# Sharing the first layer's scaling among three engines, and a transposed, shorter ending for the last block of the second layer

A Trainium2 kernel in raw Bass, reviewed for correctness before it was run.

## The reference

~~~python
import numpy as np
import jax
import jax.numpy as jnp
def _softmax(x, axis=-1):
    return jax.nn.softmax(x, axis=axis)
def _gelu(x):
    return jax.nn.gelu(x, approximate=True)
def _silu(x):
    return jax.nn.silu(x)
def _sigmoid(x):
    return jax.nn.sigmoid(x)
def _layernorm(x, axis=-1, eps=1e-05):
    m = jnp.mean(x, axis=axis, keepdims=True)
    v = jnp.var(x, axis=axis, keepdims=True)
    return (x - m) / jnp.sqrt(v + eps)
def _scatter_add(tgt, idx, src, axis=0):
    return tgt.at[idx].add(src)
def _segment_sum(src, seg, n):
    return jax.ops.segment_sum(src, seg, n)
kernel_name = 'mk_gnn_preln_d1_gnn_r8_5a9f36'
def setup_inputs(seed: int=0):
    np.random.seed(seed)
    _w = jnp.asarray
    def _rec_inputs():
        import jax
        import jax.numpy as jnp
        _gk = jax.random.key(seed)
        x = -0.000202 + 1 * jax.random.normal(jax.random.fold_in(_gk, 1), (6250, 64), jnp.float32)
        src = jax.random.randint(jax.random.fold_in(_gk, 2), (200000,), 0, 6250, jnp.int32)
        dst = jax.random.randint(jax.random.fold_in(_gk, 3), (200000,), 0, 6250, jnp.int32)
        _o = jnp.argsort(dst, stable=True)
        src = src[_o]
        dst = dst[_o]
        return (x, src, dst)
    x, src, dst = _rec_inputs()
    def _L0_gnn_setup():
        import jax, jax.numpy as jnp
        import numpy as np
        N_NODES = 12500
        N_EDGES = 200000
        D = 64
        def _ngcf_conv(x, W1, W2, src, dst, n_nodes):
            ones = jnp.ones(src.shape[0], dtype=x.dtype)
            deg_out = jnp.clip(jax.ops.segment_sum(ones, src, num_segments=n_nodes), 1.0)
            deg_in = jnp.clip(jax.ops.segment_sum(ones, dst, num_segments=n_nodes), 1.0)
            norm = jax.lax.rsqrt(deg_out[src] * deg_in[dst])
            h_src = x[src]
            h_dst = x[dst]
            msg = (h_src @ W1 + h_src * h_dst @ W2) * norm[:, None]
            agg = jax.ops.segment_sum(msg, dst, num_segments=n_nodes)
            return x @ W1 + agg
        key = jax.random.key(seed)
        ks = jax.random.split(key, 8)
        s = 1.0 / np.sqrt(D)
        return {'x': jax.random.normal(ks[0], (N_NODES, D), dtype=jnp.float32), 'edge_src': jax.random.randint(ks[1], (N_EDGES,), 0, N_NODES, dtype=jnp.int32), 'edge_dst': jax.random.randint(ks[2], (N_EDGES,), 0, N_NODES, dtype=jnp.int32), 'W1_1': jax.random.normal(ks[3], (D, D), dtype=jnp.float32) * s, 'W2_1': jax.random.normal(ks[4], (D, D), dtype=jnp.float32) * s, 'W1_2': jax.random.normal(ks[5], (D, D), dtype=jnp.float32) * s, 'W2_2': jax.random.normal(ks[6], (D, D), dtype=jnp.float32) * s}
    _L0_gnn_all = _L0_gnn_setup()
    _L0_gnn_in = {k: v for k, v in _L0_gnn_all.items() if k in ('W1_1', 'W2_1', 'W1_2', 'W2_2')}
    del _L0_gnn_all
    return {'x': x, 'src': src, 'dst': dst, 'L0_gnn_W1_1': _L0_gnn_in['W1_1'], 'L0_gnn_W2_1': _L0_gnn_in['W2_1'], 'L0_gnn_W1_2': _L0_gnn_in['W1_2'], 'L0_gnn_W2_2': _L0_gnn_in['W2_2']}
def reference(x, src, dst, L0_gnn_W1_1, L0_gnn_W2_1, L0_gnn_W1_2, L0_gnn_W2_2):
    import jax
    import jax.numpy as jnp
    def _L0_gnn_ref(x, edge_src, edge_dst, W1_1, W2_1, W1_2, W2_2):
        import jax, jax.numpy as jnp
        import numpy as np
        N_NODES = 12500
        N_EDGES = 200000
        D = 64
        def _ngcf_conv(x, W1, W2, src, dst, n_nodes):
            ones = jnp.ones(src.shape[0], dtype=x.dtype)
            deg_out = jnp.clip(jax.ops.segment_sum(ones, src, num_segments=n_nodes), 1.0)
            deg_in = jnp.clip(jax.ops.segment_sum(ones, dst, num_segments=n_nodes), 1.0)
            norm = jax.lax.rsqrt(deg_out[src] * deg_in[dst])
            h_src = x[src]
            h_dst = x[dst]
            msg = (h_src @ W1 + h_src * h_dst @ W2) * norm[:, None]
            agg = jax.ops.segment_sum(msg, dst, num_segments=n_nodes)
            return x @ W1 + agg
        n = x.shape[0]
        h = _ngcf_conv(x, W1_1, W2_1, edge_src, edge_dst, n)
        h = jax.nn.relu(h)
        h = _ngcf_conv(h, W1_2, W2_2, edge_src, edge_dst, n)
        return h
    h = jnp.maximum(_layernorm(x, axis=-1), 0.0)
    x = x + _L0_gnn_ref(h, src, dst, L0_gnn_W1_1, L0_gnn_W2_1, L0_gnn_W1_2, L0_gnn_W2_2)
    return x
_drawn_inputs = setup_inputs
def setup_inputs(seed=0):
    import zlib
    import numpy as np
    out = dict(_drawn_inputs(seed))
    spreads = {}
    factors = {}
    for name, (base, spread) in spreads.items():
        noise = np.random.default_rng([zlib.crc32(name.encode()), seed]).standard_normal(out[name].shape)
        drawn = base * np.exp(spread * noise) if base else spread * noise
        out[name] = jnp.asarray(drawn.astype(out[name].dtype))
    for name, factor in factors.items():
        out[name] = (out[name] * factor).astype(out[name].dtype)
    return out
~~~

## The kernel before

This version passed the check below.

Parts that the change does not touch are left out, as marked.

~~~python
from contextlib import ExitStack
import concourse.bass as bass
from concourse import mybir
from concourse.alu_op_type import AluOpType as ALU
FP32 = mybir.dt.float32
BF16 = mybir.dt.bfloat16
FP16 = mybir.dt.float16
FP8 = mybir.dt.float8e4
FP8E5 = mybir.dt.float8e5
I32 = mybir.dt.int32
U32 = mybir.dt.uint32
I16 = mybir.dt.int16
U16 = mybir.dt.uint16
ACT = mybir.ActivationFunctionType
AX = mybir.AxisListType
NODES, D, EDGES = 6250, 64, 200000
P, Q = 125, 50
BLOCKS = 49
WORDS = 16
PERWORD = 8
GROUPS = BLOCKS * WORDS
TILES, ROWS = 7, 112
PER_TILE = BLOCKS // TILES
SPAN = 320
WIDE = 384
STEPS = WIDE // 128
BSTEPS = WORDS * STEPS
LSTEPS = WORDS * 5 // 2
ULOWS = LSTEPS // 2
GRAIN = 16
ROWLEN = 1600
SROWS = EDGES // ROWLEN
SAMPLES = ROWLEN // GRAIN
WINDOW = SAMPLES + 1
LASTBEGIN = (EDGES - SPAN) // GRAIN
LOS_RING = 3
HOT_RING = 4
SLOTS = 18
FULL = 65535.0
EARLY_TILES = 4
EPS = 1e-5
UNIT = 2.0 ** -9
EDGE_UNIT = 2.0 ** -13
BOTH = 1.0 + 0x3C / 1024.0
SC0 = 2.0 ** 12
PITCH = 130
PIECE = 7
HALF = 8 * (Q - 1)
COLS = HALF + Q - 1
UNITS = 2 * BLOCKS
USTEPS = BSTEPS // 2
UPT = 2 * PER_TILE
KEYLEN = BLOCKS * LSTEPS * 2
STACKLEN = 2 * PER_TILE * WIDE
MID = 24
LNQ = 10
EARLY = 26
LATE = 43
# ... lines 59 to 75 left out
def gnn(nc, x, src, dst, w1_1, w2_1, w1_2, w2_2, out):
    weights = (w1_1, w2_1, w1_2, w2_2)
    with ExitStack() as ctx:
        flag = ctx.enter_context(nc.sbuf_tensor("flag", [1, 1], I32))
# ... lines 80 to 85 left out
def fast_path(nc, c, x, src, dst, weights, out, flag):
    def sb(name, shape, dt):
        return c.enter_context(nc.sbuf_tensor(name, shape, dt))
    def ps(name, shape, dt=FP32):
        return c.enter_context(nc.psum_tensor(name, shape, dt))
    def sem(name):
        return c.enter_context(nc.semaphore(name))
    ptab = nc.dram_tensor("p_table", [PER_TILE * WORDS // 2, 5, 2, 128], BF16, kind="Internal").ap()
    rtab = nc.dram_tensor("rows_table", [ROWS, 3, WIDE], FP16, kind="Internal").ap()
# ... lines 95 to 185 left out
    own = halves[:].unsqueeze(2).to_broadcast([ROWS, 2, 64])
    work_f = work[:].bitcast(FP32)
    s_hi = [work_f[:, i * D:(i + 1) * D] for i in range(2)]
    s_sum = [work_f[:, (2 + i) * D:(3 + i) * D] for i in range(2)]
    g1 = [work_f[:, (4 + i) * D:(5 + i) * D] for i in range(2)]
    pair = [work_f[:, (6 + 2 * i) * D:(8 + 2 * i) * D].rearrange("p (k f) -> p k f", k=2) for i in range(2)]
    halves_t = [work[:, (10 + 2 * i) * D:(12 + 2 * i) * D].bitcast(FP16).rearrange("p (k f) -> p k f", k=2) for i in range(2)]
    hist_of = hist[:].bitcast(U16).rearrange("p (q i) -> p q i", i=2)
    rdi_h = spread[:, 0]
    w0_scaled = words_late[:, 1024:1024 + D]
    pair_t = [work_f[:, (10 + 2 * i) * D:(12 + 2 * i) * D] for i in range(2)]
    slab = [ps(f"slab{i}", [128, 512]) for i in range(2)]
    diff = [ps(f"diff{i}", [128, 2, 512]) for i in range(2)]
    turn_t = ps("turn_t", [128, 512])
    iota_bank = ps("iota_bank", [128, 512])
    bound_ps = turn_t[:, 3 * 128:3 * 128 + D]
    windows = [diff[1][0:ROWS, 1, 0:WINDOW].unsqueeze(1),
               slab[1][0:ROWS, 0:5 * WINDOW].rearrange("p (t e) -> p t e", e=WINDOW),
               iota_bank[0:ROWS, 64:64 + WINDOW].unsqueeze(1)]
    iota_pairs = iota_bank[:, 0:64]
    iota_ps = iota_pairs.bitcast(BF16)
    acc = [diff[0][:, 0], diff[0][:, 1], iota_bank]
    turn_z = [diff[1][:, i] for i in range(2)]
    t_ps = [turn_t, slab[0]]
    sum_ps = slab[1]
    dst_in = sem("dst_in")
    consts = sem("consts")
    samples_ready = sem("samples_ready")
    rows_numbered = sem("rows_numbered")
    prev_set = sem("prev_set")
    prev_in = sem("prev_in")
    w_in = sem("w_in")
    x_zeroed = sem("x_zeroed")
    x_in = sem("x_in")
    chosen_ready = sem("chosen_ready")
# ... lines 221 to 256 left out
    stats_ready = sem("stats_ready")
    normed = sem("normed")
    h_ready = sem("h_ready")
    deg_ready = sem("deg_ready")
    deg_rooted = sem("deg_rooted")
    rdo_kept = sem("rdo_kept")
    deg_summed = sem("deg_summed")
    rdo_ready = sem("rdo_ready")
    scaled_ready = sem("scaled_ready")
    hi0_ready = sem("hi0_ready")
    parts0_ready = sem("parts0_ready")
    tile_ready = sem("tile_ready")
    acc_ready = sem("acc_ready")
    hi_saved = sem("hi_saved")
    s_ready = sem("s_ready")
    clip_ready = sem("clip_ready")
    root_ready = sem("root_ready")
    pair_ready = sem("pair_ready")
    t_ready = sem("t_ready")
# ... lines 276 to 282 left out
    z_ready = sem("z_ready")
    z_used = sem("z_used")
    g1_ready = sem("g1_ready")
    hi1_ready = sem("hi1_ready")
    parts1_ready = sem("parts1_ready")
    totals_ready = sem("totals_ready")
    totals_summed = sem("totals_summed")
    largest_taken = sem("largest_taken")
    y_ready = sem("y_ready")
    y_out = sem("y_out")
    POSITIONS = 2 * BLOCKS
    BEGIN = {t: UPT * (t - 1) - 8 for t in range(2, TILES)}
    DECODE = {u0 + after: (t, step) for t, u0 in BEGIN.items() for step, after in enumerate((0, 1, 2, 8, 9))}
    WEIGH_BESIDE = {u0 // 2 + 5: t for t, u0 in BEGIN.items()}
    FETCH_AFTER = {u0 - 6 + 2 * k: (t, k) for t, u0 in BEGIN.items() for k in range(2)}
    FIRST_SCALE, BOUND, SECOND_SCALE = 3, 6, 5
    STATS_BESIDE = [b for b in range(9, 34) if b not in WEIGH_BESIDE][:17]
    PER_BLOCK = 3
    MOMENTS = {58: 0, 59: 1, 60: 2}
    STD_AFTER, STD_BESIDE = 63, 34
    APPLY = 72
    NORM = {APPLY + i: (i % 2, i // 2) for i in range(2 * (BLOCKS // PIECE))}
    PIECES = ((0, 3), (3, 7), (7, 14), (14, 21), (21, 28), (28, 35), (35, 42), (42, 49))
    TOGETHER = 3
    SAVE_BESIDE = {3: UNITS - 2, 5: UNITS - 1}
    UNPACK_BESIDE = {b: (i // 4, i % 4) for i, b in enumerate((30, 31, 32, 33, *range(37, 45)))}
    def home(n):
        return n if n < 2 else (3, 4, 2)[n % 3]
    TURNS = {3: {20: 0, 32: 1}, 4: {18: 2}, 5: {8: 3, 44: 4}, 6: {30: 5},
             BLOCKS + 1: {}, BLOCKS + 2: {6: BLOCKS, 40: BLOCKS + 1}, BLOCKS + 3: {30: BLOCKS + 2}}
    WEIGHS = {3: {44: 0}, 4: {8: 1, 40: 2}, 5: {24: 3}, 6: {10: 4, 45: 5},
              BLOCKS + 1: {}, BLOCKS + 2: {18: BLOCKS}, BLOCKS + 3: {6: BLOCKS + 1, 45: BLOCKS + 2}}
    AHEAD = 26
    def bank(n):
        return slab[1] if n == TOGETHER else acc[n % 3]
    LARGEST_BESIDE = {BLOCKS + 3: (1, 2), BLOCKS + 4: (3, 4), BLOCKS + 5: (5, 6), **{BLOCKS + b - 1: (b,) for b in range(7, BLOCKS - 2)},
                      POSITIONS - 3: (BLOCKS - 2, BLOCKS - 1)}
    STORES = ((0, 16), (16, 32), (32, 42), (42, 48), (48, 49))
# ... lines 321 to 328 left out
    with nc.Block() as block:
        @block.sync
        def _(sp):
            def load_x():
                sp.wait_ge(x_zeroed, 1)
                for s in range(4):
                    for b0, b1 in ((0, BLOCKS - 1), (BLOCKS - 1, BLOCKS)):
                        part, n = node_rows(x, s, b0, b1)
                        sp.dma_start(x_sb[32 * s:32 * s + n, b0:b1], part).then_inc(x_in, 16)
            sp.dma_start(dst_i[0:120], dst_main[0:120]).then_inc(dst_in, 16)
            sp.dma_start(dst_i[120:SROWS], dst_main[120:SROWS]).then_inc(dst_in, 16)
            sp.wait_ge(dst_in, 32)
            for layer in range(2):
                for k in range(2):
                    sp.dma_start(wt[k * D:(k + 1) * D, layer], weights[2 * layer + k]).then_inc(w_in, 16)
            sp.wait_ge(stack_zeroed, 1)
            sp.wait_ge(rows_0_ready, 1)
# ... lines 346 to 384 left out
                if t == 1:
                    sp.wait_ge(stack_zeroed, 2)
                else:
                    sp.wait_ge(diff_ready, STEPS * PER_TILE * (t - 1))
                for k in range(3):
                    sp.dma_start(stack[32 * k:32 * k + 16, t % 2],
                                 rtab[:, k].rearrange("(j i) e -> i j e", j=PER_TILE)).then_inc(stack_in, 16)
                if t == 1:
                    load_x()
            for b0, b1 in STORES:
                sp.wait_ge(y_ready, b1)
                for s in range(4):
                    part, n = node_rows(out, s, b0, b1)
                    sp.dma_start(part, x_sb[32 * s:32 * s + n, b0:b1]).then_inc(y_out, 16)
            sp.wait_ge(y_out, 16 * 4 * len(STORES))
            sp.wait_ge(w_in, 64)
        @block.gpsimd
        def _(pool):
            nc.gpsimd.memset(prev_i[0:1], -1).then_inc(prev_set, 1)
            nc.gpsimd.memset(row_0[:], 0).then_inc(row_0_set, 1)
            nc.gpsimd.iota(samples[:, SAMPLES:WINDOW], [[0, 1]], base=0, channel_multiplier=SAMPLES,
                           allow_small_or_imprecise_dtypes=True).then_inc(rows_numbered, 1)
            nc.gpsimd.iota(first, [[PERWORD, GROUPS]], base=0, channel_multiplier=0,
                           allow_small_or_imprecise_dtypes=True).then_inc(consts, 1)
            nc.gpsimd.iota(group0[:], [[PERWORD * ROWS, TILES]], base=0, channel_multiplier=PERWORD,
                           allow_small_or_imprecise_dtypes=True).then_inc(consts, 1)
            nc.gpsimd.iota(iota_p[:], [[1, 4], [4, 32]], base=0, channel_multiplier=0,
                           allow_small_or_imprecise_dtypes=True).then_inc(consts, 1)
            nc.gpsimd.iota(of_v[:, 1], [[1, Q - 1]], base=-MID, channel_multiplier=0,
                           allow_small_or_imprecise_dtypes=True).then_inc(consts, 1)
            nc.gpsimd.iota(part_i[:], [[0, 1]], base=0, channel_multiplier=1).then_inc(consts, 1)
            nc.gpsimd.iota(odd_i[:], [[0, 1]], base=0, channel_multiplier=1).then_inc(consts, 1)
            nc.gpsimd.iota(word_no[:], [[1, WORDS]], base=0, channel_multiplier=0,
                           allow_small_or_imprecise_dtypes=True).then_inc(consts, 1)
            nc.gpsimd.memset(identb[:], 0.0).then_inc(consts, 1)
            nc.gpsimd.memset(ident[:], 0.0).then_inc(consts, 1)
            pool.wait_ge(consts, 9)
            nc.gpsimd.affine_select(out=identb[:], in_=identb[:], compare_op=ALU.not_equal, fill=1.0,
# ... lines 423 to 425 left out
            def fetch(t, k):
                nc.gpsimd.indirect_dma_start(
                    out=fine[t][:, k], out_offset=None, in_=(src_rows, dst_rows)[k],
                    in_offset=bass.IndirectOffsetOnAxis(ap=begin_i[:, t:t + 1], axis=0)).then_inc(fine_in[t][k], 16)
            def add_degrees(b):
                pool.wait_ge(slab_saved, 2 * b + 2)
# ... lines 432 to 478 left out
            nc.gpsimd.indirect_dma_start(
                out=fine[1][0:GRAIN, 0], out_offset=None, in_=src_rows,
                in_offset=bass.IndirectOffsetOnAxis(ap=row_0[:, 0:1], axis=0)).then_inc(tried, 16)
            pool.wait_ge(consts, 11)
            pool.wait_ge(begin_ready, 1)
# ... lines 484 to 496 left out
            pool.wait_ge(consts, 15)
            nc.gpsimd.memset(x_sb[:, BLOCKS - 1:BLOCKS], 0.0).then_inc(x_zeroed, 1)
            for u in range(UNITS):
                if u % 2 == 1 and u // 2 < BLOCKS - 1:
# ... lines 501 to 511 left out
            def product(n):
# ... lines 513 to 518 left out
                else:
                    pool.wait_ge(z_used, min(n - BLOCKS + 1, BLOCKS))
                nc.gpsimd.tensor_tensor(out=pair[a][:, 1], in0=s_sum[a], in1=h[:, b], op=ALU.mult).then_inc(product_ready, 1)
            def factors(b):
                pool.wait_ge(rdi_ready, b + 1)
                nc.gpsimd.tensor_tensor(out=rdi_rdo[:, b:b + 1], in0=rdi[:, b:b + 1], in1=rdo[:, b:b + 1],
                                        op=ALU.mult).then_inc(g_scale, 1)
                nc.gpsimd.tensor_scalar(rdi_h[:, b:b + 1], rdi[:, b:b + 1], unscale1[:, 0:1], UNIT, ALU.mult,
                                        ALU.mult).then_inc(h_scale, 1)
            def low_part(b):
                pool.wait_ge(hi1_ready, b + 1)
                nc.gpsimd.tensor_tensor(out=parts1[:, b, D:2 * D], in0=g1[b % 2], in1=parts1[:, b, 0:D],
                                        op=ALU.subtract).then_inc(parts1_ready, 1)
            pool.wait_ge(rdo_kept, 1)
            for n in range(POSITIONS):
                if n == BLOCKS:
                    low_part(n - 1)
                product(n)
                if n < BLOCKS:
                    factors(n)
                if 2 <= n < 5:
                    low_part(n - 2)
                if 4 <= n < BLOCKS:
                    low_part(n - 1)
        @block.vector
        def _(dve):
# ... lines 545 to 581 left out
            def bound_begin(t0, t1):
                nc.vector.tensor_scalar(begin_i[:, t0:t1], begin[:, t0:t1], float(LASTBEGIN), 0.0, ALU.min,
                                        ALU.max).then_inc(begin_ready, 1)
            def find_first_begin():
                dve.wait_ge(window_ready, 1)
# ... lines 587 to 670 left out
            def unpack(n, fields=range(4)):
                if n >= 5:
                    dve.wait_ge(acc_ready, n - 2)
                if n < BLOCKS:
                    dve.wait_ge(slab_saved, 2 * n + 2)
# ... lines 676 to 685 left out
                if 3 in fields:
                    ins.then_inc(tile_ready, 1)
            find_first_begin()
            choose_rows(ROWS, GROUPS)
# ... lines 690 to 714 left out
            dve.wait_ge(slab_ready, UNITS - 1)
            nc.vector.tensor_tensor(out=degrees, in0=rdo[:], in1=slab[0][:, 0:Q - 1], op=ALU.add).then_inc(deg_summed, 1)
            dve.wait_ge(deg_summed, 2)
            dve.wait_ge(slab_ready, UNITS)
            nc.vector.tensor_tensor(out=degrees, in0=degrees, in1=slab[1][:, 0:Q - 1], op=ALU.add).then_inc(deg_summed, 1)
            dve.wait_ge(deg_summed, 3)
            nc.vector.tensor_scalar(rdo[:], degrees, 1.0, None, ALU.max).then_inc(deg_ready, 1)
            nc.vector.memset(parts0[:, :, 128:129], 1.0 / UNIT)
            dve.wait_ge(deg_rooted, 1)
            nc.vector.reciprocal(rdo_sc0[:], rdo[:]).then_inc(rdo_ready, 1)
            dve.wait_ge(rdo_ready, 1)
            dve.wait_ge(normed, BLOCKS // PIECE)
            def scaled_piece(i):
                qs = slice(*PIECES[i])
                nc.vector.tensor_tensor(out=scaled[:, qs], in0=h[:, qs],
                                        in1=rdo_sc0[:, qs].unsqueeze(2).to_broadcast([128, qs.stop - qs.start, D]),
                                        op=ALU.mult).then_inc(scaled_ready, 1)
            def low_piece(i):
                qs = slice(*PIECES[i])
                dve.wait_ge(hi0_ready, i + 1)
                nc.vector.scalar_tensor_tensor(parts0[:, qs, D:2 * D], scaled[:, qs], 0.0, parts0[:, qs, 0:D],
                                               ALU.max, ALU.subtract).then_inc(parts0_ready, 1)
            scaled_piece(0)
            for i in range(1, len(PIECES)):
                scaled_piece(i)
                low_piece(i - 1)
            low_piece(len(PIECES) - 1)
            nc.vector.tensor_scalar(rdo[:], rdo_sc0[:], 1.0 / SC0, None, ALU.mult).then_inc(rdo_kept, 1)
            dve.wait_ge(rdo_kept, 1)
            def sums(n):
                b, a = n % BLOCKS, n % 2
                unscale = 1.0 / (SC0 * UNIT) if n < BLOCKS else unscale1[:, 0:1]
                dve.wait_ge(hi_saved, n + 1)
                if n < BLOCKS:
                    dve.wait_ge(root_ready, n + 1)
                    dve.wait_ge(h_ready, n + 1)
# ... lines 751 to 755 left out
                if n < BLOCKS:
                    nc.vector.tensor_scalar(root[:, b:b + 1], root_in[:, b:b + 1], 1.0, None,
                                            ALU.max).then_inc(clip_ready, 1)
                    dve.wait_ge(clip_ready, n + 1)
                dve.wait_ge(s_ready, n + 1)
# ... lines 761 to 769 left out
            def finish(n):
                b, a = n % BLOCKS, n % 2
                dve.wait_ge(z_ready, n + 1)
                if n < BLOCKS:
                    dve.wait_ge(g_scale, n + 1)
                    if n >= 2:
                        dve.wait_ge(parts1_ready, n - 1)
                    nc.vector.tensor_scalar(g1[a], turn_z[a][:, 0:D], rdi_rdo[:, b:b + 1], 0.0,
                                            ALU.mult, ALU.max).then_inc(g1_ready, 1)
                else:
                    nc.vector.scalar_tensor_tensor(x_sb[:, b], turn_z[a][:, 0:D], rdi[:, b:b + 1], x_sb[:, b],
                                                   ALU.mult, ALU.add).then_inc(y_ready, 1)
            dve.wait_ge(los_ready, BLOCKS)
            dve.wait_ge(diff_ready, UNITS * STEPS // 2)
# ... lines 784 to 798 left out
            nc.vector.tensor_reduce(out=totals[:, 0:1], in_=degrees, axis=AX.X, op=ALU.add)
            unpack(6)
            low_turned(3)
            for n in range(TOGETHER + 1, POSITIONS + 1):
                finish(n - 1)
                if n == BLOCKS:
                    dve.wait_ge(root_ready, BLOCKS)
                    nc.vector.tensor_reduce(out=totals[:, 1:2], in_=deg_in[:], axis=AX.X,
                                            op=ALU.add).then_inc(totals_ready, 1)
                if n < POSITIONS:
                    if n >= BLOCKS:
                        dve.wait_ge(z_used, min(n - BLOCKS + 1, BLOCKS))
                    sums(n)
                    if n + 3 < POSITIONS:
                        unpack(n + 3, (0, 1))
                    if n < BLOCKS:
                        low_turned(n)
                    if n + 3 < POSITIONS:
                        unpack(n + 3, (2, 3))
                for b in LARGEST_BESIDE.get(n, ()):
                    if b > 1:
                        dve.wait_ge(largest_taken, b - 1)
                    nc.vector.tensor_tensor(out=largest[:], in0=largest[:] if b > 1 else flat_words[:, 0:Q * SLOTS],
                                            in1=words[:, b].rearrange("p q s -> p (q s)"),
                                            op=ALU.max).then_inc(largest_taken, 1)
                if n == POSITIONS - 2:
                    dve.wait_ge(largest_taken, BLOCKS - 1)
                    v(nc.vector.tensor_scalar(largest[:], largest[:], FULL, None, ALU.is_ge))
                    nc.vector.tensor_reduce(out=totals[:, 2:3], in_=largest[:], axis=AX.X,
                                            op=ALU.max).then_inc(totals_ready, 1)
                if n == POSITIONS - 1:
                    dve.wait_ge(totals_summed, 1)
                    v(nc.vector.tensor_scalar(checks[:, 0:2], sum_ps[0:1, 0:2], float(EDGES), None, ALU.is_equal))
                    v(nc.vector.tensor_scalar(checks[:, 2:3], sum_ps[0:1, 2:3], 0.0, None, ALU.is_equal))
                    v(nc.vector.tensor_tensor(out=checks[:, 0:1], in0=checks[:, 0:1], in1=checks[:, 1:2], op=ALU.mult))
                    v(nc.vector.tensor_tensor(out=flag[:], in0=checks[:, 0:1], in1=checks[:, 2:3], op=ALU.mult))
        @block.tensor
        def _(pe):
            def keep_running(count):
                for i in range(count):
                    nc.tensor.matmul(diff[1][:, 0, 0:128], identb[:], identb[:], start=True, stop=True)
            pe.wait_ge(consts, 10)
            keep_running(24)
            pe.wait_ge(samples_ready, 1)
            pe.wait_ge(rows_numbered, 1)
            for t in range(TILES):
# ... lines 845 to 848 left out
                if t in (0, TILES - 1):
                    ins.then_inc(window_ready, 1)
            def turn():
                pe.wait_ge(p_saved, 1)
                for j in range(STEPS):
                    ins = nc.tensor.matmul(turn_t[:, j * ROWS:(j + 1) * ROWS], p_rows[:, j * 128:(j + 1) * 128],
                                           identb[0:ROWS, 0:ROWS], start=True, stop=True)
                ins.then_inc(turned, 1)
            def weigh_hots(m):
                if m >= 2:
                    pe.wait_ge(weights_ready, m - 1)
                for bank, (u, k) in enumerate(slots(m)):
# ... lines 861 to 866 left out
                    ins = nc.tensor.matmul(diff[m % 2][:, bank, 0:HALF],
                                           stack[0:80, t % 2, j, k * 128:(k + 1) * 128],
                                           select[0:80, i * HALF:(i + 1) * HALF], start=True, stop=True)
                ins.then_inc(diff_ready, 1)
            def products(u):
                if u >= 2:
# ... lines 873 to 878 left out
                for step in range(USTEPS):
# ... lines 880 to 884 left out
                    ins = nc.tensor.matmul(to, los[:, u // 2 % LOS_RING, u % 2 * ULOWS + low], pairs,
                                           start=(step == 0), stop=(step == USTEPS - 1), skip_group_check=True)
                ins.then_inc(slab_ready, 1)
            keep_running(10)
            turn()
# ... lines 890 to 892 left out
            for u in range(UNITS):
                for m in pairs_beside(u):
                    weigh_hots(m)
                products(u)
                if u == BOUND:
                    pe.wait_ge(wabs_ready, 1)
                    pe.wait_ge(consts, 15)
                    nc.tensor.matmul(bound_ps, norms, wabs, start=True, stop=True).then_inc(bound_ready, 1)
            pe.wait_ge(los_ready, BLOCKS)
            def turn_pair(n):
                a = n % 2
                pe.wait_ge(pair_ready, n + 1)
                pe.wait_ge(product_ready, n + 1)
                if n >= 2:
                    pe.wait_ge(t_hi_saved, min(n - 1, BLOCKS))
                    pe.wait_ge(t_lo_saved, min(n - 1, BLOCKS))
                if n - 2 >= BLOCKS:
                    pe.wait_ge(t_saved, n - 1 - BLOCKS)
                nc.tensor.transpose(t_ps[a][:, 0:128], pair[a].rearrange("p k f -> p (k f)"),
                                    ident[:]).then_inc(t_ready, 1)
            def weigh(n):
                a = n % 2
                if n < BLOCKS:
# ... lines 916 to 918 left out
                if n >= 2:
                    if n - 2 < BLOCKS:
                        pe.wait_ge(z_used, n - 1)
                    else:
                        pe.wait_ge(y_ready, n - 1 - BLOCKS)
                        pe.wait_ge(z_used, BLOCKS)
                if n < BLOCKS:
                    for half in range(2):
                        for part in range(2):
                            ins = nc.tensor.matmul(turn_z[a][:, 0:D], halves_t[a][:, half], w0_parts[:, part],
                                                   start=(half + part == 0), stop=(half + part == 2))
                    ins.then_inc(z_ready, 1)
                else:
                    nc.tensor.matmul(turn_z[a][:, 0:D], pair_t[a], wt[:, 1], start=True, stop=True).then_inc(z_ready, 1)
            pe.wait_ge(tile_ready, TOGETHER)
            for i in range(len(PIECES) + 1):
                pe.wait_ge(parts0_ready, min(i + 1, len(PIECES)))
                for n, (q0, q1) in ((n, PIECES[i - (n == 2)]) for n in range(TOGETHER) if 0 <= i - (n == 2) < len(PIECES)):
                    for q in range(q0, q1):
                        ins = nc.tensor.matmul(bank(n)[:, 0:2 * D + 1], tiles[home(n)][:, q], parts0[:, q, 0:2 * D + 1],
                                               start=(q == 0), stop=(q == BLOCKS - 1))
                    if q1 == BLOCKS:
                        ins.then_inc(acc_ready, 1)
            pe.wait_ge(slab_saved, UNITS)
            for n in range(TOGETHER, POSITIONS):
# ... lines 944 to 950 left out
                for q in range(BLOCKS):
                    if n == BLOCKS and q == BLOCKS - 2:
                        pe.wait_ge(parts1_ready, BLOCKS - 1)
                    if n == BLOCKS and q == BLOCKS - 1:
                        break
                    if n == BLOCKS + 1 and q == AHEAD:
                        pe.wait_ge(parts1_ready, BLOCKS)
                        nc.tensor.matmul(bank(BLOCKS)[:, 0:width], tiles[home(BLOCKS)][:, BLOCKS - 1],
                                         parts1[:, BLOCKS - 1, 0:width], start=False, stop=True).then_inc(acc_ready, 1)
                    ins = nc.tensor.matmul(bank(n)[:, 0:width], tiles[home(n)][:, q], parts[:, q, 0:width],
                                           start=(q == 0), stop=(q == BLOCKS - 1))
                    if q in turns:
                        turn_pair(turns[q])
                    if q in weighs:
                        weigh(weighs[q])
                    if n == POSITIONS - 1 and q == EARLY - 3:
                        pe.wait_ge(totals_ready, 2)
                        nc.tensor.matmul(sum_ps[0:1, 0:3], ones[:], totals[:], start=True,
                                         stop=True).then_inc(totals_summed, 1)
                if n != BLOCKS:
                    ins.then_inc(acc_ready, 1)
            turn_pair(POSITIONS - 1)
            weigh(POSITIONS - 1)
        @block.scalar
        def _(act):
            def save_keys():
                act.wait_ge(turned, 1)
                to = keys[:, 0:UPT * ULOWS, :].rearrange("e (i s) d -> e i s d", s=5)
                for k, first_low in ((0, 0), (2, 3)):
                    nc.scalar.activation(to[:, :, first_low:first_low + 2],
                                         turn_t[:, k * ROWS:(k + 1) * ROWS].rearrange("e (i g) -> e i g", g=2)
                                         .unsqueeze(3).to_broadcast([128, ROWS // 2, 2, 2]), ACT.Copy)
                for k in range(2):
                    half = slice(64 * k, 64 * k + 64)
                    mine = turn_t[half, ROWS:2 * ROWS].rearrange("e (i k) -> e k i", k=2)[:, k]
                    ins = nc.scalar.activation(to[half, :, 2], mine.unsqueeze(2).to_broadcast([64, ROWS // 2, 2]), ACT.Copy)
                ins.then_inc(keys_ready, 1)
            def save_weights(m):
                act.wait_ge(diff_ready, m + 1)
# ... lines 990 to 994 left out
                nc.scalar.activation(bass.AP(to.tensor, to.offset, [to.ap[0], [step, 2], [STEPS * BLOCKS, 8], [1, BLOCKS]]),
                                     diff[m % 2][:, :, 0:HALF].rearrange("p i (g v) -> p i g v", v=BLOCKS),
                                     ACT.Relu, scale=BOTH / EDGE_UNIT).then_inc(weights_ready, 1)
            def save_words(u):
                act.wait_ge(slab_ready, u + 1)
                mine = slab[u % 2][:]
                first, step = (0, BLOCKS) if u % 2 else (8 * BLOCKS, -BLOCKS)
                nc.scalar.activation(words[:, u // 2, 0:Q - 1, 9 * (u % 2):9 * (u % 2) + 9],
                                     bass.AP(mine.tensor, mine.offset + first, [mine.ap[0], [1, BLOCKS], [step, 9]]),
                                     ACT.Copy).then_inc(slab_saved, 1)
            act.dma_start(prev_i[1:SROWS], bass.AP(dst.tensor, dst.offset + ROWLEN - GRAIN,
                                                   [[ROWLEN, SROWS - 1], [1, GRAIN]])).then_inc(prev_in, 16)
            act.wait_ge(dve_steps, 1)
            nc.scalar.activation(root_of_one[:], ones[:], ACT.Sqrt)
            act.wait_ge(dst_in, 32)
            nc.scalar.activation(samples[:, 0:SAMPLES], dst_i[:, GRAIN - 1:ROWLEN:GRAIN], ACT.Copy).then_inc(samples_ready, 1)
            save_keys()
            act.wait_ge(stack_zeroed, 1)
# ... lines 1013 to 1017 left out
            for u in range(UNITS):
# ... lines 1019 to 1021 left out
                    act.wait_ge(var_ready, 1)
                    act.wait_ge(consts, 15)
                    nc.scalar.activation(std[:], var[:], ACT.Sqrt, scale=1.0 / D,
                                         bias=eps[:, 0:1]).then_inc(std_ready, 1)
                if u < UNITS - 2:
                    save_words(u)
            act.wait_ge(deg_ready, 1)
            nc.scalar.activation(rdo[:], rdo[:], ACT.Sqrt, scale=SC0 ** -2).then_inc(deg_rooted, 1)
            for i, (q0, q1) in enumerate(PIECES):
                act.wait_ge(scaled_ready, i + 1)
                nc.scalar.activation(parts0[:, q0:q1, 0:D], scaled[:, q0:q1], ACT.Relu).then_inc(hi0_ready, 1)
                if i in SAVE_BESIDE:
                    act.wait_ge(deg_summed, 3)
                    save_words(SAVE_BESIDE[i])
            def keep_positive(n):
                act.wait_ge(normed, BLOCKS // PIECE)
                nc.scalar.activation(h[:, n], h[:, n], ACT.Relu).then_inc(h_ready, 1)
            def save_t(n):
                act.wait_ge(t_ready, n + 1)
                if n >= 2:
                    act.wait_ge(z_ready, n - 1)
                if n < BLOCKS:
                    nc.scalar.activation(halves_t[n % 2][:, 0], t_ps[n % 2][:, 0:128], ACT.Copy).then_inc(t_hi_saved, 1)
                else:
                    nc.scalar.activation(pair_t[n % 2], t_ps[n % 2][:, 0:128], ACT.Copy).then_inc(t_saved, 1)
            def save_layer(n):
                act.wait_ge(g1_ready, n + 1)
                nc.scalar.activation(parts1[:, n, 0:D], g1[n % 2], ACT.Copy).then_inc(hi1_ready, 1)
                act.wait_ge(h_scale, n + 1)
                act.wait_ge(pair_ready, n + 1)
                act.wait_ge(product_ready, n + 1)
                nc.scalar.activation(h[:, n], turn_z[n % 2][:, 0:D], ACT.Relu, scale=rdi_h[:, n:n + 1]).then_inc(z_used, 1)
            def save_sums(n):
                b, a = n % BLOCKS, n % 2
                unscale = 1.0 / (SC0 * UNIT) if n < BLOCKS else unscale1[:, 0:1]
                if n == 0:
                    keep_positive(0)
                act.wait_ge(acc_ready, n + 1)
                if n >= 2:
                    act.wait_ge(s_ready, n - 1)
                nc.scalar.activation(s_hi[a], bank(n)[:, 0:D], ACT.Copy, scale=unscale).then_inc(hi_saved, 1)
                if n < BLOCKS:
                    nc.scalar.activation(deg_in[:, b:b + 1], bank(n)[:, 2 * D:2 * D + 1], ACT.Copy)
# ... lines 1065 to 1071 left out
            save_t(1)
            save_sums(3)
            save_layer(0)
            save_t(2)
            save_layer(1)
            save_layer(2)
            save_sums(4)
            save_t(3)
            save_layer(3)
            for n in range(TOGETHER + 2, POSITIONS + 1):
                save_t(n - 1)
                if n == BLOCKS:
                    save_layer(n - 1)
                if n < POSITIONS:
                    save_sums(n)
                if n < BLOCKS:
                    save_layer(n - 1)
def general_start(nc, c, x, src, dst, weights, out):
    kit = Kit()
    def sb(name, shape, dt, c=c):
        return c.enter_context(nc.sbuf_tensor(name, shape, dt))
    def ps(name, shape, c=c, dt=FP32):
        return c.enter_context(nc.psum_tensor(name, shape, dt))
    def sem(name, c=c):
        return c.enter_context(nc.semaphore(name))
    kit.sb, kit.ps, kit.sem = sb, ps, sem
    kit.src, kit.dst = src, dst
# ... lines 1099 to 1108 left out
    with ExitStack() as c1:
# ... lines 1110 to 1119 left out
        with nc.Block() as block:
            @block.sync
            def _(sp):
                sp.dma_start(h[0:P].rearrange("p q f -> p (q f)"), kit.x_v).then_inc(loaded, 16)
                for n, w in enumerate(weights):
                    sp.dma_start(wt[0:D, n, :], w).then_inc(loaded, 16)
                sp.wait_ge(loaded, 80)
            @block.gpsimd
# ... lines 1128 to 1158 left out
def general_path(nc, kit):
# ... lines 1160 to 1162 left out
    TILES = EDGES // P
    gtab = nc.dram_tensor("g_table", [NODES, D], FP32, kind="Internal").ap()
    stab = nc.dram_tensor("s_table", [NODES + P, D], FP32, kind="Internal").ap()
    with ExitStack() as c:
# ... lines 1167 to 1203 left out
        def scatter(name, to, gather):
            with ExitStack() as c1:
# ... lines 1206 to 1216 left out
                PER_TILE = 48 if gather else 32
# ... lines 1218 to 1370 left out
_INS = ["x", "src", "dst", "L0_gnn_W1_1", "L0_gnn_W2_1", "L0_gnn_W1_2", "L0_gnn_W2_2"]
_OUTS = [((NODES, D), "float32")]
def kernel(**inputs):
# ... lines 1374 to 1379 left out
    for name in _INS:
        a = _np.ascontiguousarray(inputs[name])
        arrays[f"in_{name}_dram"] = a
        args.append(nc.dram_tensor(f"in_{name}_dram", a.shape, _mybir.dt.from_np(a.dtype), kind="ExternalInput").ap())
    for i, (shape, dtype) in enumerate(_OUTS):
        dt = _mybir.dt.from_np(_np.dtype(dtype))
        args.append(nc.dram_tensor(f"out_{i}_dram", shape, dt, kind="ExternalOutput").ap())
# ... lines 1387 to 1390 left out
~~~

## The change

The change shortens two serial stretches of the graph kernel. At the start of layer one, GpSimd scales four of the eight pieces of `h`, and VectorE makes the high half of the first piece itself, so TensorE can begin sooner. For the last block of layer two, the aggregation is computed already transposed, the node's own `h @ W1` term is added beforehand, and the weights are stacked twice so that high and low sums need no separate addition or transpose. Warm-up matmuls, a later totals check and a final store split over two queues fill the remaining gaps.

~~~diff
--- before.py
+++ after.py
@@ -191,8 +191,11 @@
     pair = [work_f[:, (6 + 2 * i) * D:(8 + 2 * i) * D].rearrange("p (k f) -> p k f", k=2) for i in range(2)]
     halves_t = [work[:, (10 + 2 * i) * D:(12 + 2 * i) * D].bitcast(FP16).rearrange("p (k f) -> p k f", k=2) for i in range(2)]
     hist_of = hist[:].bitcast(U16).rearrange("p (q i) -> p q i", i=2)
     rdi_h = spread[:, 0]
+    beside = mixed[:, 2 * Q * 64:2 * Q * 64 + 1024].bitcast(FP32).rearrange("p (i c) -> p i c", i=4)
+    h_t, s_t, product_t = [beside[:, i] for i in range(3)]
+    wt_twice = beside[:, 3].rearrange("p (k f) -> p k f", k=2)
     w0_scaled = words_late[:, 1024:1024 + D]
     pair_t = [work_f[:, (10 + 2 * i) * D:(12 + 2 * i) * D] for i in range(2)]
     slab = [ps(f"slab{i}", [128, 512]) for i in range(2)]
     diff = [ps(f"diff{i}", [128, 2, 512]) for i in range(2)]
@@ -207,8 +210,9 @@
     acc = [diff[0][:, 0], diff[0][:, 1], iota_bank]
     turn_z = [diff[1][:, i] for i in range(2)]
     t_ps = [turn_t, slab[0]]
     sum_ps = slab[1]
+    h_turn_ps, own_ps = slab[1][:, 128:256], slab[1][:, 256:256 + D]
     dst_in = sem("dst_in")
     consts = sem("consts")
     samples_ready = sem("samples_ready")
     rows_numbered = sem("rows_numbered")
@@ -262,8 +266,9 @@
     rdo_kept = sem("rdo_kept")
     deg_summed = sem("deg_summed")
     rdo_ready = sem("rdo_ready")
     scaled_ready = sem("scaled_ready")
+    scaled_by_pool = sem("scaled_by_pool")
     hi0_ready = sem("hi0_ready")
     parts0_ready = sem("parts0_ready")
     tile_ready = sem("tile_ready")
     acc_ready = sem("acc_ready")
@@ -288,8 +293,15 @@
     totals_ready = sem("totals_ready")
     totals_summed = sem("totals_summed")
     largest_taken = sem("largest_taken")
     y_ready = sem("y_ready")
+    wt_twice_in = sem("wt_twice_in")
+    h_turned = sem("h_turned")
+    h_t_saved = sem("h_t_saved")
+    own_ready = sem("own_ready")
+    own_added = sem("own_added")
+    s_t_ready = sem("s_t_ready")
+    product_t_ready = sem("product_t_ready")
     y_out = sem("y_out")
     POSITIONS = 2 * BLOCKS
     BEGIN = {t: UPT * (t - 1) - 8 for t in range(2, TILES)}
     DECODE = {u0 + after: (t, step) for t, u0 in BEGIN.items() for step, after in enumerate((0, 1, 2, 8, 9))}
@@ -303,8 +315,9 @@
     APPLY = 72
     NORM = {APPLY + i: (i % 2, i // 2) for i in range(2 * (BLOCKS // PIECE))}
     PIECES = ((0, 3), (3, 7), (7, 14), (14, 21), (21, 28), (28, 35), (35, 42), (42, 49))
     TOGETHER = 3
+    SCALED_BY_POOL = (1, 3, 5, 7)
     SAVE_BESIDE = {3: UNITS - 2, 5: UNITS - 1}
     UNPACK_BESIDE = {b: (i // 4, i % 4) for i, b in enumerate((30, 31, 32, 33, *range(37, 45)))}
     def home(n):
         return n if n < 2 else (3, 4, 2)[n % 3]
@@ -390,11 +403,15 @@
                     sp.dma_start(stack[32 * k:32 * k + 16, t % 2],
                                  rtab[:, k].rearrange("(j i) e -> i j e", j=PER_TILE)).then_inc(stack_in, 16)
                 if t == 1:
                     load_x()
+            sp.wait_ge(deg_ready, 1)
+            for k in range(2):
+                for half in range(2):
+                    sp.dma_start(wt_twice[half * D:(half + 1) * D, k], weights[2 + k]).then_inc(wt_twice_in, 16)
             for b0, b1 in STORES:
                 sp.wait_ge(y_ready, b1)
-                for s in range(4):
+                for s in range(4 if b1 < BLOCKS else 2):
                     part, n = node_rows(out, s, b0, b1)
                     sp.dma_start(part, x_sb[32 * s:32 * s + n, b0:b1]).then_inc(y_out, 16)
             sp.wait_ge(y_out, 16 * 4 * len(STORES))
             sp.wait_ge(w_in, 64)
@@ -528,10 +545,16 @@
             def low_part(b):
                 pool.wait_ge(hi1_ready, b + 1)
                 nc.gpsimd.tensor_tensor(out=parts1[:, b, D:2 * D], in0=g1[b % 2], in1=parts1[:, b, 0:D],
                                         op=ALU.subtract).then_inc(parts1_ready, 1)
+            pool.wait_ge(rdo_ready, 1)
+            for i in SCALED_BY_POOL:
+                qs = slice(*PIECES[i])
+                nc.gpsimd.tensor_tensor(out=scaled[:, qs], in0=h[:, qs],
+                                        in1=rdo_sc0[:, qs].unsqueeze(2).to_broadcast([128, qs.stop - qs.start, D]),
+                                        op=ALU.mult).then_inc(scaled_by_pool, 1)
             pool.wait_ge(rdo_kept, 1)
-            for n in range(POSITIONS):
+            for n in range(POSITIONS - 1):
                 if n == BLOCKS:
                     low_part(n - 1)
                 product(n)
                 if n < BLOCKS:
@@ -733,12 +756,19 @@
                 qs = slice(*PIECES[i])
                 dve.wait_ge(hi0_ready, i + 1)
                 nc.vector.scalar_tensor_tensor(parts0[:, qs, D:2 * D], scaled[:, qs], 0.0, parts0[:, qs, 0:D],
                                                ALU.max, ALU.subtract).then_inc(parts0_ready, 1)
+            def high_piece(i):
+                qs = slice(*PIECES[i])
+                dve.wait_ge(scaled_ready, i + 1)
+                nc.vector.tensor_scalar(parts0[:, qs, 0:D], scaled[:, qs], 0.0, None, ALU.max).then_inc(hi0_ready, 1)
             scaled_piece(0)
-            for i in range(1, len(PIECES)):
+            high_piece(0)
+            low_piece(0)
+            for i in (2, 4, 6):
                 scaled_piece(i)
                 low_piece(i - 1)
+                low_piece(i)
             low_piece(len(PIECES) - 1)
             nc.vector.tensor_scalar(rdo[:], rdo_sc0[:], 1.0 / SC0, None, ALU.mult).then_inc(rdo_kept, 1)
             dve.wait_ge(rdo_kept, 1)
             def sums(n):
@@ -804,9 +834,9 @@
                 if n == BLOCKS:
                     dve.wait_ge(root_ready, BLOCKS)
                     nc.vector.tensor_reduce(out=totals[:, 1:2], in_=deg_in[:], axis=AX.X,
                                             op=ALU.add).then_inc(totals_ready, 1)
-                if n < POSITIONS:
+                if n < POSITIONS - 1:
                     if n >= BLOCKS:
                         dve.wait_ge(z_used, min(n - BLOCKS + 1, BLOCKS))
                     sums(n)
                     if n + 3 < POSITIONS:
@@ -821,18 +851,27 @@
                     nc.vector.tensor_tensor(out=largest[:], in0=largest[:] if b > 1 else flat_words[:, 0:Q * SLOTS],
                                             in1=words[:, b].rearrange("p q s -> p (q s)"),
                                             op=ALU.max).then_inc(largest_taken, 1)
                 if n == POSITIONS - 2:
+                    dve.wait_ge(own_ready, 1)
+                    nc.vector.tensor_tensor(out=x_sb[:, BLOCKS - 1], in0=x_sb[:, BLOCKS - 1], in1=own_ps,
+                                            op=ALU.add).then_inc(own_added, 1)
                     dve.wait_ge(largest_taken, BLOCKS - 1)
-                    v(nc.vector.tensor_scalar(largest[:], largest[:], FULL, None, ALU.is_ge))
-                    nc.vector.tensor_reduce(out=totals[:, 2:3], in_=largest[:], axis=AX.X,
-                                            op=ALU.max).then_inc(totals_ready, 1)
+                    v(nc.vector.tensor_reduce(out=totals[:, 2:3], in_=largest[:], axis=AX.X, op=ALU.max))
+                    nc.vector.tensor_scalar(totals[:, 2:3], totals[:, 2:3], FULL, None, ALU.is_ge).then_inc(totals_ready, 1)
                 if n == POSITIONS - 1:
                     dve.wait_ge(totals_summed, 1)
                     v(nc.vector.tensor_scalar(checks[:, 0:2], sum_ps[0:1, 0:2], float(EDGES), None, ALU.is_equal))
                     v(nc.vector.tensor_scalar(checks[:, 2:3], sum_ps[0:1, 2:3], 0.0, None, ALU.is_equal))
                     v(nc.vector.tensor_tensor(out=checks[:, 0:1], in0=checks[:, 0:1], in1=checks[:, 1:2], op=ALU.mult))
                     v(nc.vector.tensor_tensor(out=flag[:], in0=checks[:, 0:1], in1=checks[:, 2:3], op=ALU.mult))
+                    dve.wait_ge(acc_ready, n + 1)
+                    nc.vector.tensor_scalar(s_t, bank(n)[:, 0:128], unscale1[:, 0:1], None,
+                                            ALU.mult).then_inc(s_t_ready, 1)
+                    dve.wait_ge(h_t_saved, 1)
+                    nc.vector.scalar_tensor_tensor(product_t, bank(n)[:, 0:128], unscale1[:, 0:1], h_t,
+                                                   ALU.mult, ALU.mult).then_inc(product_t_ready, 1)
+                    dve.wait_ge(own_added, 1)
         @block.tensor
         def _(pe):
             def keep_running(count):
                 for i in range(count):
@@ -898,8 +937,9 @@
                     pe.wait_ge(wabs_ready, 1)
                     pe.wait_ge(consts, 15)
                     nc.tensor.matmul(bound_ps, norms, wabs, start=True, stop=True).then_inc(bound_ready, 1)
             pe.wait_ge(los_ready, BLOCKS)
+            keep_running(34)
             def turn_pair(n):
                 a = n % 2
                 pe.wait_ge(pair_ready, n + 1)
                 pe.wait_ge(product_ready, n + 1)
@@ -956,22 +996,40 @@
                     if n == BLOCKS + 1 and q == AHEAD:
                         pe.wait_ge(parts1_ready, BLOCKS)
                         nc.tensor.matmul(bank(BLOCKS)[:, 0:width], tiles[home(BLOCKS)][:, BLOCKS - 1],
                                          parts1[:, BLOCKS - 1, 0:width], start=False, stop=True).then_inc(acc_ready, 1)
-                    ins = nc.tensor.matmul(bank(n)[:, 0:width], tiles[home(n)][:, q], parts[:, q, 0:width],
-                                           start=(q == 0), stop=(q == BLOCKS - 1))
+                    if n == POSITIONS - 1:
+                        ins = nc.tensor.matmul(bank(n)[:, 0:128], parts1[:, q, 0:2 * D], tiles[home(n)][:, q],
+                                               start=(q == 0), stop=(q == BLOCKS - 1))
+                    else:
+                        ins = nc.tensor.matmul(bank(n)[:, 0:width], tiles[home(n)][:, q], parts[:, q, 0:width],
+                                               start=(q == 0), stop=(q == BLOCKS - 1))
+                    if n == POSITIONS - 3 and q == EARLY - 16:
+                        pe.wait_ge(z_used, BLOCKS)
+                        for half in range(2):
+                            turned_h = nc.tensor.matmul(h_turn_ps[half * D:(half + 1) * D], h[:, BLOCKS - 1], ident[:],
+                                                        start=True, stop=True)
+                        turned_h.then_inc(h_turned, 1)
+                    if n == POSITIONS - 2 and q == EARLY + 8:
+                        pe.wait_ge(h_t_saved, 1)
+                        nc.tensor.matmul(own_ps, h_t[0:D], wt[0:D, 1], start=True, stop=True).then_inc(own_ready, 1)
                     if q in turns:
                         turn_pair(turns[q])
                     if q in weighs:
                         weigh(weighs[q])
-                    if n == POSITIONS - 1 and q == EARLY - 3:
+                    if n == POSITIONS - 1 and q == LATE + 2:
                         pe.wait_ge(totals_ready, 2)
                         nc.tensor.matmul(sum_ps[0:1, 0:3], ones[:], totals[:], start=True,
                                          stop=True).then_inc(totals_summed, 1)
                 if n != BLOCKS:
                     ins.then_inc(acc_ready, 1)
-            turn_pair(POSITIONS - 1)
-            weigh(POSITIONS - 1)
+            n = POSITIONS - 1
+            pe.wait_ge(wt_twice_in, 64)
+            pe.wait_ge(y_ready, n - 1 - BLOCKS)
+            pe.wait_ge(s_t_ready, 1)
+            nc.tensor.matmul(turn_z[n % 2][:, 0:D], s_t, wt_twice[:, 0], start=True, stop=False)
+            pe.wait_ge(product_t_ready, 1)
+            nc.tensor.matmul(turn_z[n % 2][:, 0:D], product_t, wt_twice[:, 1], start=False, stop=True).then_inc(z_ready, 1)
         @block.scalar
         def _(act):
             def save_keys():
                 act.wait_ge(turned, 1)
@@ -1027,10 +1085,14 @@
                     save_words(u)
             act.wait_ge(deg_ready, 1)
             nc.scalar.activation(rdo[:], rdo[:], ACT.Sqrt, scale=SC0 ** -2).then_inc(deg_rooted, 1)
             for i, (q0, q1) in enumerate(PIECES):
-                act.wait_ge(scaled_ready, i + 1)
-                nc.scalar.activation(parts0[:, q0:q1, 0:D], scaled[:, q0:q1], ACT.Relu).then_inc(hi0_ready, 1)
+                if i in SCALED_BY_POOL:
+                    act.wait_ge(scaled_by_pool, SCALED_BY_POOL.index(i) + 1)
+                else:
+                    act.wait_ge(scaled_ready, i + 1 - len([k for k in SCALED_BY_POOL if k < i]))
+                if i > 0:
+                    nc.scalar.activation(parts0[:, q0:q1, 0:D], scaled[:, q0:q1], ACT.Relu).then_inc(hi0_ready, 1)
                 if i in SAVE_BESIDE:
                     act.wait_ge(deg_summed, 3)
                     save_words(SAVE_BESIDE[i])
             def keep_positive(n):
@@ -1077,16 +1139,23 @@
             save_layer(2)
             save_sums(4)
             save_t(3)
             save_layer(3)
-            for n in range(TOGETHER + 2, POSITIONS + 1):
+            for n in range(TOGETHER + 2, POSITIONS):
+                if n == POSITIONS - 2:
+                    act.wait_ge(h_turned, 1)
+                    nc.scalar.activation(h_t, h_turn_ps, ACT.Copy).then_inc(h_t_saved, 1)
                 save_t(n - 1)
                 if n == BLOCKS:
                     save_layer(n - 1)
-                if n < POSITIONS:
+                if n < POSITIONS - 1:
                     save_sums(n)
                 if n < BLOCKS:
                     save_layer(n - 1)
+            act.wait_ge(y_ready, BLOCKS)
+            for s in range(2, 4):
+                part, n = node_rows(out, s, BLOCKS - 1, BLOCKS)
+                act.dma_start(part, x_sb[32 * s:32 * s + n, BLOCKS - 1:BLOCKS]).then_inc(y_out, 16)
 def general_start(nc, c, x, src, dst, weights, out):
     kit = Kit()
     def sb(name, shape, dt, c=c):
         return c.enter_context(nc.sbuf_tensor(name, shape, dt))
~~~

## The check

The check is the build for the chip, then a run in the instruction-level simulator with its race detector on. The run must end, and the outputs must be finite and agree with the reference within bounds. The ways it can end:

A. it passes
B. a data race: two accesses to the same memory (SBUF, PSUM or DRAM) that nothing orders, a PSUM bank conflict among them
C. a semaphore race: a wait that different increments can meet, or an increment or clear that is not ordered with a wait and can change what the wait sees
D. deadlock or hang: instructions wait on each other for ever, whether the build finds the cycle, the simulator stops, or the run times out
E. NaN or inf turns up in an output or on the way
F. wrong values: finite, but they differ from the reference by more than the check allows
G. a read of memory that was never written or still holds another tile's data, or an access out of bounds
H. the build refuses the kernel: no space, an operand or instruction that the hardware rules do not allow, or a check of the builder such as low-precision accumulation
I. the chip stops the program with an error

## The review, before the run

**First-layer pieces, data.** GpSimd writes pieces 1, 3, 5 and 7 of `scaled` after `pool.wait_ge(rdo_ready, 1)`. That increment follows all of TensorE's unit products, because VectorE waits on `slab_ready` up to `UNITS`. Normalisation appears to be GpSimd's own earlier work. ScalarE waits for all eight pieces before `keep_positive` overwrites `h`. Its `scaled_ready` thresholds for pieces 0, 2, 4 and 6 are 1, 2, 3 and 4, matching VectorE's four increments. `parts0_ready` still rises in piece order 0 to 7.

**First-layer pieces, `hi0_ready`.** This place deserves the least trust. Before, only ScalarE raised this semaphore. Now VectorE raises it in `high_piece(0)`, and ScalarE raises it for pieces 1 to 7.

- ScalarE's first increment needs `scaled_ready >= 1` and `scaled_by_pool >= 1`. Neither implies that `high_piece(0)` has finished.
- `low_piece(0)` runs `dve.wait_ge(hi0_ready, 1)` and reads `parts0[:, 0:3, 0:D]`, which `high_piece(0)` writes.
- The value 1 can therefore come from VectorE's piece 0 or from ScalarE's piece 1. Only the first makes the read safe.
- VectorE program order does not close this. The Trainium skill's page "VectorE: DVE Perf Modes" says a same-engine read after write still needs a semaphore. The kernel itself follows that rule, as in `dve.wait_ge(clip_ready, n + 1)`.

On likely timing VectorE wins: two operations on 192 columns, against a 256-column GpSimd product followed by an activation. Values would then be right, but no line enforces that order. Later thresholds are sounder, since ScalarE's piece 2 needs `scaled_piece(2)`, issued after `high_piece(0)`. In other places the visible code keeps producers apart, for example `t_hi_saved` and `t_lo_saved`, and the new `scaled_by_pool`, while `y_out` is raised by two engines and is waited on only as a total.

**Transposed last block, algebra.** `parts1.T @ tiles` gives `[hi; lo]` by node. Multiplying by `[W1; W1]`, and by `[W2; W2]` after the product with `[h^T; h^T]`, restores both terms. `own_ps` supplies `h @ W1` unscaled, so `finish(97)` multiplies only the neighbour part by `rdi`. This assumes `unscale1` is the same on all partitions, as its earlier uses require.

**PSUM.**
- `h_turn_ps` and `own_ps` lie in `slab[1]`, whose block-3 sums were consumed long before n = 95.
- TensorE waits for `h_t_saved` before writing `own_ps`.
- The `sum_ps` write waits for `totals_ready >= 2`, which VectorE raises after the own-term add.
- Reuse of `turn_z[1]` waits for `y_ready >= 47`, which is `finish(95)`.
- Bank `acc[1]` is read only by VectorE at the last position.
- `keep_running(34)` writes `diff[1]` bank 0. Its earlier reader is `save_weights`, whose output the products need, though their wait is not shown.

**Counts.**
- `z_ready` reaches 97 + 1 = 98.
- `acc_ready` reaches 98.
- `y_out` gets 16 + 2 + 2 = 20 DMAs, so 320, and is waited on only as a total.
- `wt_twice_in` gets four DMAs, so 64.
- `largest_taken` gets 48.
- The dropped product, sums and turn for position 97 have no remaining waiter.

**Deadlock.** TensorE's `h_t_saved` wait at n = 96 needs only ScalarE's work after n = 95. The totals wait at q = 45 comes after `weigh(96)`. No cycle was found.

**Memory and dtypes.** `beside` takes 1024 two-byte elements of `mixed`, giving four aligned FP32 slabs. Its size and earlier users are not shown. The weight DMA waits for `deg_ready`, after all products. Both new FP32 matmul pairs have matching types. Taking the maximum before `is_ge` leaves the overflow test unchanged.

Chances: A 33%, B 8%, C 49%, D 2%, E 1%, F 3%, G 2%, H 2%, I 0%.
Forecast: C

## The result

The version failed with a semaphore race.

~~~text
SemaphoreRace: DVE (I-1577) waits for semaphore $170 hi0_ready >= 1, which can be met by DVE (I-1575) (incremented it to 1) and also by Activation (I-13610) (incremented it to 2): on hardware the wait may pass after either.
~~~

## The repair

A later version passed the same check. Against the failing version:

~~~diff
--- before.py
+++ after.py
@@ -262,18 +262,19 @@
     normed = sem("normed")
     h_ready = sem("h_ready")
     deg_ready = sem("deg_ready")
     deg_rooted = sem("deg_rooted")
     rdo_kept = sem("rdo_kept")
     deg_summed = sem("deg_summed")
     rdo_ready = sem("rdo_ready")
     scaled_ready = sem("scaled_ready")
     scaled_by_pool = sem("scaled_by_pool")
+    first_hi0_ready = sem("first_hi0_ready")
     hi0_ready = sem("hi0_ready")
     parts0_ready = sem("parts0_ready")
     tile_ready = sem("tile_ready")
     acc_ready = sem("acc_ready")
     hi_saved = sem("hi_saved")
     s_ready = sem("s_ready")
     clip_ready = sem("clip_ready")
     root_ready = sem("root_ready")
     pair_ready = sem("pair_ready")
@@ -748,25 +749,28 @@
             dve.wait_ge(rdo_ready, 1)
             dve.wait_ge(normed, BLOCKS // PIECE)
             def scaled_piece(i):
                 qs = slice(*PIECES[i])
                 nc.vector.tensor_tensor(out=scaled[:, qs], in0=h[:, qs],
                                         in1=rdo_sc0[:, qs].unsqueeze(2).to_broadcast([128, qs.stop - qs.start, D]),
                                         op=ALU.mult).then_inc(scaled_ready, 1)
             def low_piece(i):
                 qs = slice(*PIECES[i])
-                dve.wait_ge(hi0_ready, i + 1)
+                if i == 0:
+                    dve.wait_ge(first_hi0_ready, 1)
+                else:
+                    dve.wait_ge(hi0_ready, i)
                 nc.vector.scalar_tensor_tensor(parts0[:, qs, D:2 * D], scaled[:, qs], 0.0, parts0[:, qs, 0:D],
                                                ALU.max, ALU.subtract).then_inc(parts0_ready, 1)
             def high_piece(i):
                 qs = slice(*PIECES[i])
                 dve.wait_ge(scaled_ready, i + 1)
-                nc.vector.tensor_scalar(parts0[:, qs, 0:D], scaled[:, qs], 0.0, None, ALU.max).then_inc(hi0_ready, 1)
+                nc.vector.tensor_scalar(parts0[:, qs, 0:D], scaled[:, qs], 0.0, None, ALU.max).then_inc(first_hi0_ready, 1)
             scaled_piece(0)
             high_piece(0)
             low_piece(0)
             for i in (2, 4, 6):
                 scaled_piece(i)
                 low_piece(i - 1)
                 low_piece(i)
             low_piece(len(PIECES) - 1)
             nc.vector.tensor_scalar(rdo[:], rdo_sc0[:], 1.0 / SC0, None, ALU.mult).then_inc(rdo_kept, 1)
~~~

## Which parts matter

Each of these was run through the same check:

- only the part of the repair at lines 271 to 271 (from `hi0_ready = sem("hi0_ready")`) of the failing version: failed with a semaphore race, as before
- the repair without its part at lines 757 to 757 (from `dve.wait_ge(hi0_ready, i + 1)`) of the failing version: failed with a data race ("RaceCondition: Single-core race (core 0) / READ(los) without proper synchronization with prior op WRITE(los) which is DVE instruction #190, but this READ is only synchronized with DVE instructions through #189. / Prior Instruction I-1575 : DVE TensorScalarPtr wait:S[scaled_ready]>=1 out=[dt.float16@los_set:[[15360, 128], [130, 3], [1, 64]]] in=[dt.float32@los_set+4096:[[7680, 128], [1, 192]], 0] op0=AluOpType.max reverse0=False op1=AluOpType.bypass reverse1=False apply_transpose=False is_tensor_scalar_addr=False is_scalar_tensor_tensor=False is_tensor_te")
- the repair without its part at lines 763 to 763 (from `nc.vector.tensor_scalar(parts0[:, qs, 0:D], scaled[:, qs], 0.0, None, `) of the failing version: deadlocked ("DeadlockException: Deadlock detected! / simulate(): machine quiescent with 54 timeline(s) still parked — deadlock: /   core 0 I-13612: parked on SemWait { wait: SyncWait { sync_type: semaphore, id: 168, ant_name: Some("scaled_ready"), wait_mode: sem_ge_imm, wait_value: Some(2), wait_reg: None }, receive_overhead_ns: 8 }")

## Why

**The fault.** Before the change, only ScalarE raised `hi0_ready`. In the failing version two engines raise it for different pieces. VectorE's `high_piece(0)` ends in `.then_inc(hi0_ready, 1)`. ScalarE, under `if i > 0:`, raises the same semaphore for pieces 1 to 7. VectorE's `low_piece(0)` then runs `dve.wait_ge(hi0_ready, i + 1)`, which is a wait for 1. It reads `parts0[:, qs, 0:D]`, which `high_piece(0)` has just been issued to write.

ScalarE's first increment comes after `scaled_ready >= 1` and `scaled_by_pool >= 1`. Those show that pieces 0 and 1 have been scaled. Neither shows that `high_piece(0)` has finished. Its increment can therefore arrive before VectorE's, and the count of 1 does not say which piece is ready.

**The message.** I-1575 is `high_piece(0)`: the second part run prints it as a TensorScalarPtr that waits for `scaled_ready` and applies `max`. I-1577 belongs to `low_piece(0)`, whose wait is the only one on `hi0_ready` for the value 1. I-13610 raised the count from 1 to 2, so it is ScalarE's first increment, for piece 1. In the simulated order VectorE came first. The checker objects because nothing enforces that order.

**The repair.** It works through its parts together.

- `first_hi0_ready` gives piece 0 a semaphore with one producer and one increment. The declaration alone failed as before, because nothing used it.
- `high_piece` raises `first_hi0_ready`. Without this line the run deadlocked. In VectorE's order, `low_piece(0)` waits for an increment that nobody makes, ahead of `scaled_piece(2)`. So `scaled_ready` stays at 1. ScalarE, past piece 1, waits for piece 2 with threshold 2 + 1 - 1 = 2, which matches the parked wait on `scaled_ready` for 2.
- `low_piece(0)` waits for `first_hi0_ready`, and `low_piece(i)` for later pieces waits for `hi0_ready` at `i`. Without this part the run failed with a data race. The wait for 1 could then be met by ScalarE alone, and the read was left unordered with I-1575's write. That run shows that ScalarE's increment does not protect the data.

In the full repair `hi0_ready` is raised by ScalarE only, in piece order, so its i-th increment is for piece i. The thresholds 1 to 7 match its seven increments. This is a cure of the ordering, not a silencing of the check.

If the old wait were kept, `low_piece(7)` would also ask for 8 while only 7 increments exist. The race was reported first, so that hang was not run.

**What is not involved.** The printed repair leaves GpSimd's share of the scaling, the transposed last block, the extra warm-up matmuls, the moved totals check and the split store as they were. The later version with them passed.

**What is not settled.** The report names only the wait for 1. Whether the checker would have objected to the failing version's later thresholds is not shown.

## On a chip

It could do harm: if ScalarE's increment for piece 1 arrives first, `low_piece(0)` may subtract old bytes of `parts0` and leave a wrong low half for piece 0. The Trainium skill's page "VectorE: DVE Perf Modes" reports stale same-engine reads without a semaphore on trn2. In the simulated order VectorE's increment came first, and how often a chip would reverse it was not run.

## The review in hindsight

The forecast was right, and for the right cause. The deciding step was to list both engines that now raise `hi0_ready` and to ask what value 1 proves: "The value 1 can therefore come from VectorE's piece 0 or from ScalarE's piece 1. Only the first makes the read safe." Refusing to let VectorE program order close the gap was also right. The part run that kept the old wait supports it: it failed with a data race whose printed writer is `high_piece(0)`. The reader is not printed, but `low_piece(0)`, on the same engine, fits it.

What can be faulted is any weight that the chance of a pass gave to "On likely timing VectorE wins". That was true of the simulated run, where VectorE raised the count to 1 and ScalarE to 2, and the checker still refused. Likely arrival order bears on the values of one run, not on whether two unordered increments can meet one wait. With no line found to order them, 33% for a pass was generous.

## What to carry to other kernels

When part of a stage's work moves to another engine, list every engine that raises the stage's completion semaphore, and ask of each wait whether its count can be reached by the wrong producer. Where no wait orders the increments of two producers and some wait takes less than their total, give each its own semaphore, then recount every threshold and move the increment and the wait together: here one without the other gave a deadlock or a data race. A consumer that reads what an earlier instruction on the same VectorE queue wrote should still have a wait that follows from that producer's own completion, directly or through other waits, and a favourable arrival order in simulation does not stand in for it.
